# A change to a kernel

A Trainium2 kernel in raw Bass. Each change is traced through the code before it is run; then its result is given, and at the end why.

## The inputs

From the reference program:

~~~python
kernel_name = 'mk_gnn_preln_d4_gnn_r64_c71d2c'
~~~

The reference program's inputs, by name, type and shape:

~~~text
x: float32 [100000, 128]
src: int32 [50000]
dst: int32 [50000]
edge_attr_64: float32 [50000, 64]
edge_weight: float32 [50000]
L0_gnn_W1: float32 [320, 256]
L0_gnn_b1: float32 [256]
L0_gnn_W2: float32 [256, 128]
L0_gnn_b2: float32 [128]
L1_gnn_W: float32 [128, 128]
L1_gnn_b: float32 [128]
L2_gnn_W1: float32 [128, 512]
L2_gnn_b1: float32 [512]
L2_gnn_W2: float32 [512, 128]
L2_gnn_b2: float32 [128]
L3_gnn_W: float32 [128, 128]
L3_gnn_b: float32 [128]
~~~

## The kernel

This version passes the check below. Parts that the changes do not touch are left out, as marked.

~~~python
import concourse.bass as bass
from concourse import mybir
from contextlib import ExitStack
F32 = mybir.dt.float32
F32R = mybir.dt.float32r
I32 = mybir.dt.int32
ALU = mybir.AluOpType
ACT = mybir.ActivationFunctionType
AX = mybir.AxisListType
D = 128
N = 100000
E = 50000
NODE_TURNS = -(-N // 512)
# ... lines 14 to 24 left out
TILES = WINDOW // 128
# ... lines 26 to 31 left out
class Turn:
# ... lines 33 to 35 left out
    def slot(self, d=2):
        assert self.stride % d == 0
        return self.const % d
    def use(self, d=2):
        return self.const // d if self.i is None else i_times(self.i, self.stride // d) + self.const // d
# ... lines 41 to 52 left out
        def at(k):
            if i is None and not 0 <= const - k < part.count:
                return None
            return Turn(i, const - k, 0 if i is None else unroll)
# ... lines 57 to 64 left out
def wait_past(eng, sem, value):
    if not isinstance(value, int) or value > 0:
        eng.wait_ge(sem, value)
class Steps:
    def __init__(self, eng, sem, per_turn):
        self.eng, self.sem, self.per_turn, self.turn, self.done = eng, sem, per_turn, None, 0
    def begin(self, turn):
        self.turn, self.done = turn, 0
    def inc(self, instruction):
        self.done += 1
        instruction.then_inc(self.sem, 1)
    def wait(self):
        self.eng.wait_ge(self.sem, self.turn.n * self.per_turn + self.done)
    def end(self):
        assert self.done == self.per_turn, (self.done, self.per_turn)
def build(nc, x, src, dst, ea, ew, m1_w1, m1_b1, m1_w2, m1_b2, l1_w, l1_b, g_w1, g_b1, g_w2, g_b2, l3_w, l3_b, out):
    ctx = ExitStack()
    def sb(name, shape, dt=F32):
        return ctx.enter_context(nc.sbuf_tensor(name, shape, dt))
    def sem(name):
        return ctx.enter_context(nc.semaphore(name))
    def dram(name, shape, dt=F32):
        return nc.dram_tensor(name, shape, dt, kind="Internal").ap()
    with ctx:
# ... lines 89 to 136 left out
        win_w = sb("win_w", [128, NODE_TURNS, TILES])
# ... lines 138 to 157 left out
        dinv = sb("dinv", [128, 4 * NODE_TURNS])
        rows = sb("rows", [128, 2, 8, 128])
        xn = sb("xn", [128, 8, 128])
        xw = sb("xw", [128, 2, 4, 128])
# ... lines 162 to 171 left out
        stats = sb("stats", [128, 8, 6])
        mv = sb("mv", [128, 2, 8, 2])
        sd = sb("sd", [128, 2, 8])
        rstd = sb("rstd", [128, 2, 8])
        nmr = sb("nmr", [128, 2, 8])
        cnt = sb("cnt", [128, 4])
        off = sb("off", [128, 4])
        off2 = sb("off2", [128, 4])
        hTs, hTd = sb("hTs", [128, 512]), sb("hTd", [128, 512])
        eT = sb("eT", [64, 512])
        ehid = sb("ehid", [128, 2, 512])
        mout = sb("mout", [128, 2, 4, 128])
        dout = sb("dout", [128, 2, 4, DW])
        na = sb("na", [128, 4, 512])
        nb = sb("nb", [128, 4, 4 * DW])
        nt = sb("nt", [128, 4, 512])
        no = sb("no", [128, 4, 512])
        ntmp = sb("ntmp", [128, 2, 512])
        nT = sb("nT", [128, 2, 512])
        nhid = sb("nhid", [128, 4, 512])
        nstats = sb("nstats", [128, 4, 6])
        nmv = sb("nmv", [128, 2, 4, 2])
        nsd = sb("nsd", [128, 2, 8])
# ... lines 195 to 201 stand in the diff
        zero_ready = sem("zero_set")
        d1_row_ready = sem("d1_row_set")
        ready = sem("constants_ready")
        loads = sem("constants_loaded")
        pad_ready = sem("pad_index_set")
        lists_in = sem("lists_in")
        lists_float = sem("lists_float")
        lists_out = sem("lists_out")
        spare_set = sem("spare_group_set")
        tables = sem("tables_loaded")
        x1_set = sem("x1_set")
        dummies_set = sem("dummy_rows_set")
        targets_set = sem("d1_and_s3_set")
        gates = sem("pool_gates")
        sp_gates = sem("sp_gates")
        tables_f = sem("tables_float")
# ... lines 218 to 222 left out
        class Edge:
            def __init__(self, tag, norm=True, lead=False):
                self.gidx_ready = sem(f"{tag}_gidx_ready")
                self.loaded = [sem(f"{tag}_loaded{u}") for u in range(4)]
                self.gathered = self.loaded[0:2]
# ... lines 228 to 231 left out
                self.summed = sem(f"{tag}_summed")
# ... lines 233 to 237 left out
                if norm:
                    self.var_ready = sem(f"{tag}_var_ready")
                    self.sd_ready = sem(f"{tag}_sd_ready")
                    self.norm_ready = sem(f"{tag}_norm_ready")
                    self.xn_ready = sem(f"{tag}_xn_ready")
        node_loaded = [sem(f"node_loaded{u}") for u in range(4)]
        node_stored = [sem(f"node_stored{u}") for u in range(4)]
        class Flow:
# ... lines 246 to 250 left out
            def loaded(self, t):
                return self.loads_before + self.loads * (t.use(4) + 1)
            def slot_stored(self, t):
                return self.stores_before + self.stores * t.use(4)
        class Node(Flow):
            def __init__(self, tag, loads, stores, after, own):
                super().__init__(loads, stores, after)
                self.result = sem(f"{tag}_result")
                self.inputs_read = sem(f"{tag}_inputs_read") if "inputs" in own else self.result
# ... lines 260 to 265 left out
        mlp, wag, gc1, gc2, gra = Edge("mlp", lead=True), Edge("wag", lead=True), Edge("gc1", norm=False), Edge("gc2", norm=False), Edge("gra")
        n_x2 = Node("n_x2", 2, 3, None, ("inputs", "dve"))
        n_gcn = Node("n_gcn", 1, 2, n_x2, ("inputs", "turn"))
        n_x3 = Node("n_x3", 2, 1, n_gcn, ("dve",))
        n_out = Node("n_out", 2, 1, n_x3, ("turn", "dve"))
        class Windowed(Flow):
            def __init__(self, e, n, loads, stores, after):
                super().__init__(loads, stores, after)
                self.e, self.n = e, n
                self.gidx_ready, self.gathered = e.gidx_ready, e.loaded
                self.eq_ready, self.summed, self.sums_out = e.eq_ready, e.summed, e.out_ready
                self.result = n.result
        w_x2 = Windowed(wag, n_x2, 1, 2, None)
        w_gcn = Windowed(gc1, n_gcn, 1, 1, w_x2)
        w_x3 = Windowed(gc2, n_x3, 2, 1, w_gcn)
        w_out = Windowed(gra, n_out, 1, 1, w_x3)
        ea_loaded = [sem(f"ea_loaded{u}") for u in range(2)]
        turned = sem("mlp_turned")
        turned_out = sem("mlp_turned_out")
        hid_psum = sem("mlp_hidden")
        hid_out = sem("mlp_hidden_out")
        msg_psum = sem("mlp_messages")
        msg_high = sem("mlp_messages_high")
# ... lines 289 to 295 stand in the diff
        product = sem("window_product")
        bias_rows_zeroed = sem("bias_rows_zeroed")
        win_iotas = sem("window_iotas")
        below_steps = sem("edges_below_steps")
        window_lists_set = sem("window_lists_set")
        window_block_set = sem("window_blocks_set")
        counted = sem("edges_below_counted")
        counts_psum = sem("edges_below_summed")
        start_steps = sem("window_start_steps")
        blocks_out = sem("blocks_out")
        blocks_in = sem("window_blocks_gathered")
        win_psum = sem("window_tables_transposed")
        win_out = sem("window_tables_copied")
        xw_ready = sem("wag_weighted_rows")
        aggT_psum = sem("wag_sums_transposed")
        aggT_out = sem("wag_sums_copied")
        x2_ready = sem("x2_ready")
        x2_norm = sem("x2_norm_ready")
        x2_norm_steps = sem("x2_norm_steps")
        nsd_ready = sem("x2_sd_ready")
# ... lines 316 to 327 left out
        def row4(t):
            return t[:, :].rearrange("p (a f) -> p a f", a=1).to_broadcast([128, 4, 128])
        def each4(t, n):
            return t[:, bass.ds(n * 4, 4)].rearrange("p (s a) -> p s a", a=1).to_broadcast([128, 4, 128])
# ... lines 332 to 350 left out
        def rows4(t):
            return rows[:, :, :, :].rearrange("p u (v s) f -> p (u v) s f", s=4)[:, t.slot(4), :, :]
        def xn2(t):
            return xn[:, 4 * t.slot():4 * t.slot() + 4, :]
        def window_lists(buf):
            return buf[0:HALF, :, :].rearrange("g u f -> g (u f)")[:, 0:3 * WINDOW]
        def win(tab, t):
            return tab[:, bass.ds(t.n, 1), :].rearrange("p a s -> p (a s)")
        block = ctx.enter_context(nc.Block())
        @block.sync
        def _(sp):
# ... lines 362 to 372 left out
            consts += [(to[:, :], of.rearrange("(a n) -> a n", a=1).to_broadcast([128, 128]))
# ... lines 374 to 402 left out
            def load_idx_row(e, of, t):
                wait_past(sp, e.row_read, t.n - 1)
                sp.dma_start(idx_row[:, t.slot(), :], of[bass.ds(t.n * 512, 512)].rearrange("(a n) -> a n", a=1).to_broadcast([128, 512]))\
# ... lines 406 to 434 left out
            def node_io(flow, inputs_read, ins, outs, sums=None):
                def step(at):
                    new = at(0)
                    if new:
                        if sums and new.first():
                            sp.wait_ge(sums.scattered, 64 * EDGE_TURNS)
                        wait_past(sp, inputs_read, new.n - 3)
                        for of, buf in ins:
                            sp.dma_start(buf[:, new.slot(4), 0:4 * of.shape[1]], nodes(of, new.n)).then_inc(node_loaded[new.slot(4)], 16)
                    for to, buf, result, lag in outs:
                        old = at(lag)
                        if old:
                            sp.wait_ge(result, old.n + 1)
# ... lines 448 to 452 left out
            def stored(flow):
                def wait():
                    for u in range(4):
                        sp.wait_ge(node_stored[u], flow.stores_done)
                return wait
# ... lines 458 to 460 left out
            passes(sp, set_targets, [
                (x1_whole, node_io(w_x2, n_x2.inputs_read, [(x1, na)], [(x2, nt, x2_ready, 4), (h2, no, n_x2.result, 6)])),
                (stored(w_x2), node_io(w_gcn, n_gcn.inputs_read, [(h2, na)], [(z2, no, n_gcn.result, 6)])),
                (stored(w_gcn), node_io(w_x3, n_x3.result, [(z2, na), (x2, nb)], [(x3, no, n_x3.result, 4)])),
                (stored(w_x3), node_io(w_out, n_out.result, [(x3, na)], [(out, no, n_out.result, 4)])),
                (stored(w_out), None),
            ], [
                (row_slots_free(mlp), idx_rows(wag),
                 node_io(n_x2, n_x2.inputs_read, [(x1, na), (d1, nb)],
                         [(x2, nt, x2_ready, 4), (h2, no, n_x2.result, 4), (s2, no, n_x2.result, 4)], wag)),
                (row_slots_free(wag), idx_rows(gc1),
                 node_io(n_gcn, n_gcn.inputs_read, [(s2, na)], [(z2, no, n_gcn.result, 4), (t2, no, n_gcn.result, 4)], gc1)),
                (row_slots_free(gc1), idx_rows(gc2), node_io(n_x3, n_x3.result, [(x2, na), (t2, nb)], [(x3, no, n_x3.result, 4)], gc2)),
                (row_slots_free(gc2), idx_rows(gra), node_io(n_out, n_out.result, [(x3, na), (s3, nb)], [(out, no, n_out.result, 4)], gra)),
# ... lines 475 to 477 left out
        def _(pool):
# ... lines 479 to 503 left out
            def edge_step(e, of, tiles, rows_read, to, buf, lag, target_set):
                def step(at):
                    new, old = at(0), at(lag)
                    if new:
                        gate((e.gidx_ready, new.n + 1), (rows_read, new.n - 1))
                        for s in range(tiles):
                            pool.indirect_dma_start(rows[:, new.slot(), s, :], None, of,
                                                    bass.IndirectOffsetOnAxis(ap=gidx[:, new.slot(), s:s + 1], axis=0))\
                                .then_inc(e.gathered[new.slot()], 16)
# ... lines 513 to 523 left out
            def gather_window_blocks():
                gate((blocks_out, 64), (window_block_set, 2))
                for h, buf in enumerate((na, nt)):
# ... lines 527 to 533 left out
            step, lag = edge_step(mlp, x, 8, mlp.xn_ready, x1, mout, 5, [(x1_set, 32), (dummies_set, 80)])
            run(pool, Part(EDGE_TURNS, lag, step))
            def whole(flow):
                def wait():
                    for u in range(4):
                        gate((node_stored[u], flow.stores_done))
                return wait
            def gathers(w, of, rows_read):
                def step(at):
                    t = at(0)
                    gate((w.gidx_ready, t.n + 1), (rows_read, t.n - 3))
                    for s in range(TILES):
                        pool.indirect_dma_start(rows4(t)[:, s, :], None, of,
                                                bass.IndirectOffsetOnAxis(ap=wgidx[:, t.slot(4), s:s + 1], axis=0))\
                            .then_inc(w.gathered[t.slot(4)], 16)
# ... lines 549 to 553 left out
            passes(pool, nothing, [
                (x1_whole, gathers(w_x2, x1, wag.xn_ready)),
                (whole(w_x2), gathers(w_gcn, h2, split_ready)),
                (whole(w_gcn), gathers(w_x3, z2, gc2.summed)),
                (whole(w_x3), gathers(w_out, x3, gra.xn_ready)),
            ], [
                (x1_whole, batches(wag, x1, wag.xn_ready, d1, dout, [(targets_set, 32 * EDGE_TURNS)])),
# ... lines 561 to 565 left out
        def _(dve):
# ... lines 567 to 615 left out
            V.scalar_tensor_tensor(out=over[:, :], in0=block_f[:, :], scalar=float(BLOCK), in1=start[:, :, 1],
                                   op0=ALU.mult, op1=ALU.subtract).then_inc(start_steps, 1)
# ... lines 618 to 625 left out
            V.tensor_copy(d1_row[:, :, 0:D], l1b[:, :].rearrange("p (a f) -> p a f", a=1).to_broadcast([128, 8, D])).then_inc(d1_row_ready, 1)
# ... lines 627 to 639 left out
            for of, to in ((na, nb), (nt, no)):
# ... lines 641 to 643 left out
            for h in range(2):
                for tab in (win_src, win_dst, win_w):
# ... lines 646 to 653 left out
            def cols(t, n):
                return t[:, bass.ds(n * 4, 4)]
            def copy_cols(to, of):
                return V.tensor_scalar(to, of, 1.0, None, ALU.mult)
            def set_gidx(e, n, slot, tabs):
                for j, tab in enumerate(tabs):
                    ins = V.tensor_scalar(gidx[:, slot, 4 * j:4 * j + 4], cols(tab, n), float(N - 1), None, ALU.min)
                ins.then_inc(e.gidx_ready, 1)
            def set_next_gidx(e, new, tabs):
                wait_past(dve, e.gathered[1 - new.slot()], 64 * len(tabs) * (new.use() + new.slot()))
                set_gidx(e, new.n + 1, 1 - new.slot(), tabs)
            def row_stats(steps, count, rows_of, st, mean_var, between=None):
                for s in range(count):
                    steps.inc(V.bn_stats(st[:, s, :], rows_of(s)))
                steps.wait()
                between()
                for s in range(count):
                    ins = V.bn_aggr(mean_var[:, s, :], st[:, s, :])
                return ins
            def scale_and_bias(e, steps, t, count):
                dve.wait_ge(e.sd_ready, t.n + 1)
                steps.inc(V.reciprocal(rstd[:, t.slot(), 0:count], sd[:, t.slot(), 0:count]))
                steps.wait()
                V.scalar_tensor_tensor(out=nmr[:, t.slot(), 0:count], in0=mv[:, t.slot(), 0:count, 0], scalar=-1.0,
                                       in1=rstd[:, t.slot(), 0:count], op0=ALU.mult, op1=ALU.mult).then_inc(e.norm_ready, 1)
# ... lines 679 to 684 left out
            def leaders(steps, t):
                for s in range(4):
                    steps.inc(V.scalar_tensor_tensor(out=junk[:, s, :], in0=idx_row[:, t.slot(), :],
                                                     scalar=key[:, t.slot(), s:s + 1], in1=rank[:, s, :],
                                                     op0=ALU.is_equal, op1=ALU.mult, accum_out=cnt[:, s:s + 1]))
                steps.inc(V.tensor_tensor(off[:, :], dummy_f[:, :], key[:, t.slot(), :], ALU.subtract))
                steps.wait()
                steps.inc(V.scalar_tensor_tensor(out=off2[:, :], in0=cnt[:, :], scalar=LATER, in1=off[:, :], op0=ALU.is_ge, op1=ALU.mult))
                steps.wait()
# ... lines 694 to 697 left out
            def mlp_step(at):
# ... lines 699 to 705 left out
                if new:
                    steps.begin(new)
                    dve.wait_ge(mlp.gathered[new.slot()], 128 * (new.use() + 1))
                    row_stats(steps, 8, lambda s: rows[:, new.slot(), s, :], stats, mv[:, new.slot(), :, :],
                              lambda: t and lead_key(t)).then_inc(mlp.var_ready, 1)
                elif t:
                    lead_key(t)
                if t:
                    dve.wait_ge(mlp.row_loaded[t.slot()], 16 * (t.use() + 1))
                    wait_past(dve, mlp.summed, t.n - 1)
                    lead.wait()
                    equalities(t).then_inc(mlp.eq_ready, 1)
                if new:
                    scale_and_bias(mlp, steps, new, 8)
                    steps.end()
                if t:
# ... lines 722 to 725 left out
                    lead.end()
            def lead_key(t):
                lead.begin(t)
                lead.inc(copy_cols(key[:, t.slot(), :], cols(src_f, t.n)))
# ... lines 730 to 735 left out
            def wag_step(at):
                new, old = at(0), at(1)
                if new:
                    wsteps.begin(new)
                    set_next_gidx(wag, new, (src_f,))
                if old:
                    wlead.begin(old)
                    wait_past(dve, wag.scattered, 64 * (old.n - 1))
                    leaders(wlead, old).then_inc(wag.sidx_ready, 1)
                    wlead.inc(V.tensor_scalar(dout[:, old.slot(), :, D], cnt[:, :], 1.0, None, ALU.add))
                    dve.wait_ge(wag.sidx_ready, old.n + 1)
                    copy_cols(cols(leader, old.n), sidx[:, old.slot(), :]).then_inc(wag.row_read, 1)
                    wlead.end()
                if new:
                    dve.wait_ge(wag.gathered[new.slot()], 64 * (new.use() + 1))
                    row_stats(wsteps, 4, lambda s: rows[:, new.slot(), s, :], stats, mv[:, new.slot(), :, :],
                              lambda: wsteps.inc(copy_cols(key[:, new.slot(), :], cols(dst_f, new.n)))).then_inc(wag.var_ready, 1)
                if old:
                    wait_past(dve, aggT_psum, old.n)
                    dve.wait_ge(wag.xn_ready, old.n + 1)
                    V.tensor_tensor(xw[:, 0, :, :], xn[:, 0:4, :], each4(w_f, old.n), ALU.mult).then_inc(xw_ready, 1)
                if new:
                    dve.wait_ge(wag.row_loaded[new.slot()], 16 * (new.use() + 1))
                    wait_past(dve, wag.summed, new.n - 1)
                    wsteps.wait()
                    equalities(new).then_inc(wag.eq_ready, 1)
                    scale_and_bias(wag, wsteps, new, 4)
                    wsteps.end()
            wsteps = Steps(dve, wag.dve, 4 + 1 + 1)
            wlead = Steps(dve, wag.dve_lead, 6 + 1)
            xsteps = Steps(dve, n_x2.dve, 4)
            xsteps2 = Steps(dve, x2_norm_steps, 3)
            def x2_step(at):
                new, old = at(0), at(1)
                if new:
                    s, s4 = new.slot(), new.slot(4)
                    xsteps.begin(new)
                    dve.wait_ge(node_loaded[s4], n_x2.loaded(new))
                    wait_past(dve, node_stored[s4], n_x2.slot_stored(new))
                    V.tensor_tensor(by4(nt[:, s4, :]), by4(na[:, s4, :]), by4(nb[:, s4, :])[:, :, 0:D], ALU.add)\
                        .then_inc(x2_ready, 1)
                    dve.wait_ge(x2_ready, new.n + 1)
                    row_stats(xsteps, 4, lambda k: nt[:, s4, 128 * k:128 * k + 128], nstats, nmv[:, s, :, :],
                              lambda: V.tensor_copy(degree[:, s, :], by4(nb[:, s4, :])[:, :, D])).then_inc(n_x2.inputs_read, 1)
                    xsteps.end()
                if old:
                    x2_scale(old)
            def x2_scale(t):
                s = t.slot()
                xsteps2.begin(t)
                dve.wait_ge(nsd_ready, t.n + 1)
                wait_past(dve, n_x2.result, t.n - 1)
                xsteps2.inc(V.reciprocal(nrsd[:, s, :], nsd[:, s, :]))
                xsteps2.wait()
                xsteps2.inc(V.tensor_tensor(nrstd[:, s, :], nrsd[:, s, 0:4], nrsd[:, s, 4:8], ALU.mult))
                xsteps2.inc(copy_cols(cols(dinv, t.n), nrsd[:, s, 4:8]))
                xsteps2.wait()
                V.scalar_tensor_tensor(out=nnmr[:, s, :], in0=nmv[:, s, :, 0], scalar=-1.0, in1=nrstd[:, s, :],
                                       op0=ALU.mult, op1=ALU.mult).then_inc(x2_norm, 1)
                xsteps2.end()
            def plain_edges(e, norm):
                psteps = Steps(dve, e.dve, 1 + (5 if norm else 0))
                def step(at):
                    t, old = at(0), at(1)
                    if old:
                        wait_past(dve, e.scattered, 64 * (old.n - 1))
                        copy_cols(sidx[:, old.slot(), :], cols(leader, old.n)).then_inc(e.sidx_ready, 1)
                    if not t:
                        return
                    def keys():
                        psteps.inc(copy_cols(key[:, t.slot(), :], cols(dst_f, t.n)))
                    psteps.begin(t)
                    set_next_gidx(e, t, (src_f,))
                    if norm:
                        dve.wait_ge(e.gathered[t.slot()], 64 * (t.use() + 1))
                        row_stats(psteps, 4, lambda s: rows[:, t.slot(), s, :], stats, mv[:, t.slot(), :, :], keys).then_inc(e.var_ready, 1)
                    else:
                        keys()
                    dve.wait_ge(e.row_loaded[t.slot()], 16 * (t.use() + 1))
                    wait_past(dve, e.summed, t.n - 1)
                    psteps.wait()
                    equalities(t).then_inc(e.eq_ready, 1)
                    if norm:
                        scale_and_bias(e, psteps, t, 4)
                    dve.wait_ge(e.eq_ready, t.n + 1)
                    dve.sem_inc(e.row_read, 1)
                    psteps.end()
                return Part(EDGE_TURNS, 1, step)
            def gcn_step(at):
                new, mid, old = at(0), at(1), at(2)
                if new:
# ... lines 827 to 829 left out
                    V.tensor_tensor(by4(nt[:, s4, :]), by4(na[:, s4, :]), each4(dinv, new.n), ALU.mult)\
                        .then_inc(n_gcn.inputs_read, 1)
# ... lines 832 to 835 left out
            def z2_out(flow, t):
# ... lines 837 to 839 left out
                V.tensor_tensor(by4(no[:, s4, :]), by4(bank[5][:, :]), each4(dinv, t.n), ALU.mult).then_inc(n_gcn.result, 1)
# ... lines 841 to 846 left out
            def x3_step(at):
                t, s4 = at(0), at(0).slot(4)
                x3steps.begin(t)
                dve.wait_ge(node_loaded[s4], n_x3.loaded(t))
                x3steps.inc(V.tensor_tensor(by4(ntmp[:, 0, :]), by4(nb[:, s4, 0:512]), each4(dinv, t.n), ALU.mult))
                x3steps.wait()
                x3steps.inc(V.tensor_tensor(by4(ntmp[:, 1, :]), by4(ntmp[:, 0, :]), row4(gb2), ALU.add))
                x3steps.wait()
                wait_past(dve, node_stored[s4], n_x3.slot_stored(t))
                V.scalar_tensor_tensor(out=no[:, s4, :], in0=ntmp[:, 1, :], scalar=0.0, in1=na[:, s4, :],
                                       op0=ALU.max, op1=ALU.add).then_inc(n_x3.result, 1)
                x3steps.end()
            osteps = Steps(dve, n_out.dve, 1)
            def out_step(at):
                t = at(1)
                if t:
                    s4 = t.slot(4)
                    osteps.begin(t)
                    dve.wait_ge(n_out.product, t.n + 1)
                    osteps.inc(V.tensor_tensor(by4(ntmp[:, 0, :]), by4(bank[1][:, :]), row4(l3b), ALU.add))
                    osteps.wait()
                    wait_past(dve, node_stored[s4], n_out.slot_stored(t))
                    V.scalar_tensor_tensor(out=no[:, s4, :], in0=ntmp[:, 0, :], scalar=0.0, in1=na[:, s4, :],
                                           op0=ALU.max, op1=ALU.add).then_inc(n_out.result, 1)
                    osteps.end()
# ... lines 872 to 878 left out
            def window_gidx(w, n, slot):
                V.tensor_scalar(wgidx[:, slot, :], win_src[:, bass.ds(n, 1), :].rearrange("p a s -> p (a s)"), float(N - 1), None, ALU.min)\
                    .then_inc(w.gidx_ready, 1)
            def next_window_gidx(w, t):
                slot = (t.slot(4) + 3) % 4
                wait_past(dve, w.gathered[slot], 16 * TILES * (t.use(4) + (t.slot(4) > 0)))
                window_gidx(w, t.n + 3, slot)
            def one_hot(w, t):
                wait_past(dve, w.summed, t.n - 1)
                for s in range(TILES):
                    ins = V.tensor_scalar(eq[:, t.slot(), s, :].bitcast(F32R), node_no[:, :], win(win_key, t)[:, s:s + 1], None, ALU.is_equal)
                ins.then_inc(w.eq_ready, 1)
            def window_stats(w, steps, t):
                dve.wait_ge(w.gathered[t.slot(4)], 16 * TILES * (t.use(4) + 1))
                row_stats(steps, TILES, lambda s: rows4(t)[:, s, :], stats, mv[:, t.slot(), :, :],
                          lambda: next_window_gidx(w, t)).then_inc(w.e.var_ready, 1)
# ... lines 895 to 915 stand in the diff
                    dve.wait_ge(node_loaded[s4], w_x2.loaded(four))
# ... lines 917 to 926 stand in the diff
                    if at(0):
                        next_window_gidx(w, at(0))
                    if at(eq_lag):
                        one_hot(w, at(eq_lag))
                    node_last(at)
                return Part(NODE_TURNS, lag, step)
            def w_gcn_first(at):
                if at(6):
                    z2_out(w_gcn, at(6))
                if at(5):
                    hidden_half(at(5))
                if at(1):
                    t = at(1)
                    split.begin(t)
                    dve.wait_ge(w_gcn.gathered[t.slot(4)], 16 * TILES * (t.use(4) + 1))
                    wait_past(dve, gc1.summed, t.n - 1)
                    split.inc(V.tensor_scalar(high[:, t.slot(), 0:TILES, :].bitcast(F32R), rows4(t)[:, 0:TILES, :], 1.0, None, ALU.mult))
                    split.wait()
                    V.tensor_tensor(low[:, t.slot(), 0:TILES, :].bitcast(F32R), rows4(t)[:, 0:TILES, :], high[:, t.slot(), 0:TILES, :], ALU.subtract)\
                        .then_inc(split_ready, 1)
                    split.end()
            split = Steps(dve, split_steps, 1)
            gsteps = Steps(dve, gc1.dve, 1)
            def w_gcn_last(at):
                t = at(3)
                if t:
                    s4 = t.slot(4)
                    gsteps.begin(t)
                    dve.wait_ge(gc1.summed, t.n + 1)
                    dve.wait_ge(node_loaded[s4], w_gcn.loaded(t))
                    gsteps.inc(V.tensor_tensor(ntmp[:, t.slot(), :], na[:, s4, :], bank[6 + t.slot()][:, :], ALU.add))
                    gsteps.wait()
                    V.tensor_tensor(by4(nt[:, s4, :]), by4(ntmp[:, t.slot(), :]), each4(dinv, t.n), ALU.mult).then_inc(n_gcn.inputs_read, 1)
                    gsteps.end()
            w3steps = Steps(dve, n_x3.dve, 1)
            def w_x3_last(at):
                t = at(2)
                if t:
                    s4 = t.slot(4)
                    dve.wait_ge(gc2.summed, t.n + 1)
                    dve.wait_ge(node_loaded[s4], w_x3.loaded(t))
                    copy_cols(dinv_x3[:, s4, :], cols(dinv, t.n))
# ... lines 969 to 971 left out
                if t:
                    scaled, biased = nT[:, t.slot(), :], nhid[:, t.slot(), :]
                    s4 = t.slot(4)
                    w3steps.begin(t)
                    dve.wait_ge(gc2.out_ready, t.n + 1)
                    wait_past(dve, n_x3.result, t.n - 1)
                    w3steps.inc(V.tensor_tensor(by4(biased), by4(scaled), row4(gb2), ALU.add))
                    w3steps.wait()
                    wait_past(dve, node_stored[s4], w_x3.slot_stored(t))
                    V.scalar_tensor_tensor(out=no[:, s4, :], in0=biased, scalar=0.0, in1=nb[:, s4, 0:512],
                                           op0=ALU.max, op1=ALU.add).then_inc(n_x3.result, 1)
                    w3steps.end()
            w4steps = Steps(dve, gra.dve, TILES)
            w4steps2 = Steps(dve, gra_scale_steps, 1)
            def w_out_step(at):
                new, one, two, four = at(0), at(1), at(2), at(4)
                if one:
                    w4steps2.begin(one)
                    scale_and_bias(gra, w4steps2, one, TILES)
                    w4steps2.end()
                if new:
                    w4steps.begin(new)
                    window_stats(w_out, w4steps, new)
                    w4steps.end()
                if two:
                    one_hot(w_out, two)
                    dve.wait_ge(gra.xn_ready, two.n + 1)
                    V.tensor_tensor(low[:, two.slot(), 0:TILES, :].bitcast(F32R), xn2(two)[:, 0:TILES, :],
                                    high[:, two.slot(), 0:TILES, :], ALU.subtract).then_inc(out_split, 1)
                if four:
                    s4 = four.slot(4)
                    dve.wait_ge(node_loaded[s4], w_out.loaded(four))
                    dve.wait_ge(n_out.product, four.n + 1)
                    wait_past(dve, node_stored[s4], w_out.slot_stored(four))
                    V.scalar_tensor_tensor(out=no[:, s4, :], in0=bank[2 + four.slot()][:, :], scalar=0.0, in1=na[:, s4, :],
                                           op0=ALU.max, op1=ALU.add).then_inc(n_out.result, 1)
            x1_whole = lambda: dve.wait_ge(mlp.scattered, 64 * EDGE_TURNS)
            passes(dve, nothing, [
                (start_windows(w_x2, x1_whole), Part(NODE_TURNS, 5, w_x2_step)),
# ... lines 1011 to 1013 left out
            ], [
                (sums_landed(mlp, wag), Part(EDGE_TURNS, 1, wag_step), Part(NODE_TURNS, 1, x2_step)),
                (sums_landed(wag, gc1), plain_edges(gc1, False), Part(NODE_TURNS, 2, gcn_step)),
# ... lines 1017 to 1020 left out
        def _(act):
            S = nc.scalar
# ... lines 1023 to 1027 left out
            def root(e, t, count):
                act.wait_ge(e.var_ready, t.n + 1)
                S.activation(sd[:, t.slot(), 0:count], mv[:, t.slot(), 0:count, 1], ACT.Sqrt, bias=eps_c[:, :]).then_inc(e.sd_ready, 1)
            def normalise(e, t, count, func, to=xn, of=None):
                of = rows[:, t.slot(), :, :] if of is None else of
                act.wait_ge(e.norm_ready, t.n + 1)
                for s in range(count):
                    ins = S.activation(to[:, s, :], of[:, s, :], func, bias=nmr[:, t.slot(), s:s + 1],
                                       scale=rstd[:, t.slot(), s:s + 1])
                ins.then_inc(e.xn_ready, 1)
            def sums_out(e, t, of, to):
                act.wait_ge(e.summed, t.n + 1)
                wait_past(act, e.scattered, 64 * (t.n - 1))
                S.activation(to[:, t.slot(), :, 0:D], by4(of[:, :]), ACT.Copy).then_inc(e.out_ready, 1)
            def mlp_step(at):
                if at(3):
                    act.wait_ge(msg_psum, at(3).n + 1)
                    wait_past(act, mlp.summed, at(3).n - 1)
                    S.activation(high[:, at(3).slot(), :, :].bitcast(F32R), by4(bank[5][:, :]), ACT.Copy).then_inc(msg_high, 1)
                if at(0):
                    root(mlp, at(0), 8)
                if at(2):
                    for c in range(2):
                        act.wait_ge(hid_psum, 2 * at(2).n + c + 1)
                        S.activation(ehid[:, c, :], bank[3 + c][:, :], ACT.Relu, bias=b1c[:, c:c + 1]).then_inc(hid_out, 1)
                if at(1):
                    for j, (to, of, func) in enumerate(((hTs, bank[0], ACT.Relu), (hTd, bank[1], ACT.Relu), (eT, bank[2], ACT.Copy))):
                        act.wait_ge(turned, 3 * at(1).n + j + 1)
                        p = 64 if j == 2 else 128
                        S.activation(to[:, :], of[0:p, :], func).then_inc(turned_out, 1)
# ... lines 1058 to 1062 left out
            def wag_step(at):
                if at(0):
                    root(wag, at(0), 4)
                if at(1):
                    act.wait_ge(aggT_psum, at(1).n + 1)
                    S.activation(hTs[:, :], bank[0][:, :], ACT.Copy).then_inc(aggT_out, 1)
                if at(0):
                    wait_past(act, xw_ready, at(0).n)
                    normalise(wag, at(0), 4, ACT.Relu)
                if at(1):
                    sums_out(wag, at(1), bank[1], dout)
            def h2_step(at):
                if at(0):
                    x2_roots(at(0))
                if at(1):
                    h2_out(n_x2, at(1))
            def x2_roots(t):
                s = t.slot()
                act.wait_ge(n_x2.inputs_read, t.n + 1)
                S.activation(nsd[:, s, 0:4], nmv[:, s, :, 1], ACT.Sqrt, bias=eps_c[:, :])
                S.activation(nsd[:, s, 4:8], degree[:, s, :], ACT.Sqrt, bias=1.0).then_inc(nsd_ready, 1)
            def h2_out(flow, t):
                s, s4 = t.slot(), t.slot(4)
                act.wait_ge(x2_norm, t.n + 1)
                wait_past(act, node_stored[s4], flow.slot_stored(t))
                for k in range(4):
                    f = slice(128 * k, 128 * k + 128)
                    ins = S.activation(no[:, s4, f], nt[:, s4, f], ACT.Relu, bias=nnmr[:, s, k:k + 1], scale=nrstd[:, s, k:k + 1])
                ins.then_inc(n_x2.result, 1)
            def plain_out(e):
                return lambda at: at(0) and sums_out(e, at(0), bank[6 + at(0).slot()], mout)
            def gcn_step(at):
                t = at(0)
                act.wait_ge(n_gcn.turned, t.n + 1)
                S.activation(nT[:, 0, :], bank[0][:, :], ACT.Copy).then_inc(n_gcn.turned_out, 1)
                hidden_half(t)
            def hidden_half(t):
                for c in range(2):
                    act.wait_ge(ghid_psum, 4 * t.n + c + 1)
                    S.activation(nhid[:, c, :], bank[1 + c][:, :], ACT.Relu, bias=gb1[:, c:c + 1]).then_inc(ghid_act, 1)
            def gra_step(at):
                if at(0):
                    root(gra, at(0), 4)
                    wait_past(act, gra.summed, at(0).n)
                    normalise(gra, at(0), 4, ACT.Relu)
                if at(1):
                    sums_out(gra, at(1), bank[6], mout)
            def out_step(at):
                t = at(0)
                act.wait_ge(n_out.turned, t.n + 1)
                S.activation(nT[:, t.slot(), :], bank[0][:, :], ACT.Copy).then_inc(n_out.turned_out, 1)
            def sumsT_out(w, t):
                act.wait_ge(w.summed, t.n + 1)
                S.activation(nT[:, t.slot(), :], bank[t.slot()][:, :], ACT.Copy).then_inc(w.sums_out, 1)
            def w_x2_step(at):
                if at(3):
                    sumsT_out(w_x2, at(3))
                if at(0):
# ... lines 1121 to 1134 stand in the diff
                if at(6):
                    h2_out(w_x2, at(6))
            def w_gcn_step(at):
                if at(5):
                    hidden_half(at(5))
                if at(4):
                    act.wait_ge(n_gcn.turned, at(4).n + 1)
                    S.activation(nT[:, at(4).slot(), :], bank[0][:, :], ACT.Copy).then_inc(n_gcn.turned_out, 1)
            def w_x3_step(at):
                t = at(3)
                if t:
                    act.wait_ge(own_added, t.n + 1)
                    wait_past(act, n_x3.result, t.n - 1)
                    for k in range(4):
                        f = slice(128 * k, 128 * k + 128)
                        ins = S.activation(nT[:, t.slot(), f], ntmp[:, t.slot(), f], ACT.Copy, scale=dinv_x3[:, t.slot(4), k:k + 1])
                    ins.then_inc(gc2.out_ready, 1)
            def w_out_step(at):
# ... lines 1153 to 1156 left out
                if at(1):
                    wait_past(act, gra.summed, at(1).n - 1)
                    for s in range(TILES):
                        if s == 0:
                            act.wait_ge(gra.norm_ready, at(1).n + 1)
                        for to in (high[:, at(1).slot(), s, :].bitcast(F32R), xn2(at(1))[:, s, :]):
                            ins = S.activation(to, rows4(at(1))[:, s, :], ACT.Relu, bias=nmr[:, at(1).slot(), s:s + 1],
                                               scale=rstd[:, at(1).slot(), s:s + 1])
                    ins.then_inc(gra.xn_ready, 1)
# ... lines 1166 to 1181 left out
        def _(pe):
# ... lines 1183 to 1224 left out
            def mlp_step(at):
# ... lines 1226 to 1234 left out
                if t1:
                    pe.wait_ge(ea_loaded[t1.slot()], 16 * (t1.use() + (2 if last_turn(t1) else 1)))
                    pe.wait_ge(mlp.xn_ready, t1.n + 1)
# ... lines 1238 to 1243 left out
                if t4:
# ... lines 1245 to 1247 left out
                    split_sums(bank[6], t4, 4).then_inc(mlp.summed, 1)
# ... lines 1249 to 1258 left out
            def wag_step(at):
                t = at(0)
                if t:
                    pe.wait_ge(xw_ready, t.n + 1)
                    pe.wait_ge(wag.eq_ready, t.n + 1)
                    wait_past(pe, aggT_out, t.n)
                    for s in range(4):
                        ins = T.matmul(bank[0][:, :], xw[:, 0, s, :], eq[:, t.slot(), s, :], start=(s == 0), stop=(s == 3))
                    ins.then_inc(aggT_psum, 1)
                    pe.wait_ge(aggT_out, t.n + 1)
                    wait_past(pe, wag.out_ready, t.n)
# ... lines 1270 to 1272 left out
                    ins.then_inc(wag.summed, 1)
            def plain_sums(e):
                def step(at):
                    t = at(0)
                    if t:
                        pe.wait_ge(e.gathered[t.slot()], 64 * (t.use() + 1))
                        pe.wait_ge(e.eq_ready, t.n + 1)
                        wait_past(pe, e.out_ready, t.n - 1)
                        batch_sums(bank[6 + t.slot()], lambda s: rows[:, t.slot(), s, :], t.slot()).then_inc(e.summed, 1)
                return step
            def gcn_step(at):
                new, old = at(0), at(1)
                if new:
                    pe.wait_ge(n_gcn.inputs_read, new.n + 1)
                    wait_past(pe, n_gcn.turned_out, new.n)
                    turn_rows(bank[0], lambda s: nt[:, new.slot(4), 128 * s:128 * s + 128]).then_inc(n_gcn.turned, 1)
# ... lines 1289 to 1293 left out
            def second_product(t):
                pe.wait_ge(ghid_act, 2 * t.n + 2)
                pe.wait_ge(ghid_dve, 2 * t.n + 2)
                wait_past(pe, n_gcn.result, t.n)
# ... lines 1298 to 1305 left out
            def gra_step(at):
                t = at(0)
                if t:
                    pe.wait_ge(gra.xn_ready, t.n + 1)
                    pe.wait_ge(gra.eq_ready, t.n + 1)
                    wait_past(pe, gra.out_ready, t.n)
                    batch_sums(bank[6], lambda s: xn[:, s, :], t.slot()).then_inc(gra.summed, 1)
            def out_step(at):
# ... lines 1314 to 1318 left out
                if old:
                    pe.wait_ge(n_out.turned_out, old.n + 1)
                    wait_past(pe, n_out.result, old.n)
# ... lines 1322 to 1325 left out
            def product_of(t, weight, bias, done):
                for s in range(4):
                    f = slice(128 * s, 128 * s + 128)
                    T.matmul(bank[2 + t.slot()][:, f], nT[:, t.slot(), f], weight[:, :], start=True, stop=False)
# ... lines 1330 to 1336 left out
            def w_x2_step(at):
                t = at(2)
                if t:
                    pe.wait_ge(wag.eq_ready, t.n + 1)
                    pe.wait_ge(xw_ready, t.n + 1)
                    sumsT(w_x2, t, xw[:, t.slot(), :, :])
# ... lines 1343 to 1346 left out
                    ins.then_inc(w_x2.summed, 1)
                if at(3):
                    pe.wait_ge(w_x2.sums_out, at(3).n + 1)
                    wait_past(pe, n_x2.inputs_read, at(3).n - 1)
                    product_of(at(3), l1wT, 0, product)
            def sums(to, t):
                for q in range(4):
                    f = slice(128 * q, 128 * q + 128)
                    for s in range(TILES):
                        ins = T.matmul(to[:, f], eq[:, t.slot(), s, f], rows4(t)[:, s, :], start=(s == 0), stop=(s == TILES - 1))
                return ins
            def w_gcn_step(at):
# ... lines 1359 to 1362 left out
                if at(2):
# ... lines 1364 to 1366 left out
                    wait_past(pe, n_gcn.inputs_read, t.n - 1)
                    split_sums(bank[6 + t.slot()], t, TILES).then_inc(gc1.summed, 1)
                if at(4):
                    t = at(4)
                    pe.wait_ge(n_gcn.inputs_read, t.n + 1)
                    wait_past(pe, n_gcn.turned_out, t.n)
                    turn_rows(bank[0], lambda s: nt[:, t.slot(4), 128 * s:128 * s + 128]).then_inc(n_gcn.turned, 1)
                if at(5):
                    second_product(at(5))
            def w_x3_step(at):
                if at(1):
                    t = at(1)
                    pe.wait_ge(gc2.eq_ready, t.n + 1)
                    pe.wait_ge(w_x3.gathered[t.slot(4)], 16 * TILES * (t.use(4) + 1))
                    wait_past(pe, own_added, t.n - 1)
                    sums(bank[6 + t.slot()], t).then_inc(gc2.summed, 1)
            def w_out_step(at):
                t = at(2)
                if t:
# ... lines 1386 to 1391 left out
                    ins.then_inc(gra.summed, 1)
                if at(3):
                    pe.wait_ge(w_out.sums_out, at(3).n + 1)
                    wait_past(pe, n_out.result, at(3).n - 1)
# ... lines 1396 to 1428 left out
~~~

## The check

Each version is built for the chip and then run in the instruction-level simulator with its race detector on. The run must end, and the outputs must be finite and agree with the reference within bounds. A version can fail by a data race, a semaphore race, a deadlock, NaN or inf, wrong values, a read of memory that it has not written, or a refusal by the build. The simulator fills memory that was never written with NaN and refuses most reads of bytes that still belong to an earlier tile.

## Change 1, to the kernel above

~~~diff
--- before.py
+++ after.py
@@ -195,7 +195,6 @@
         nrsd = sb("nrsd", [128, 2, 8])
         nrstd = sb("nrstd", [128, 2, 4])
         nnmr = sb("nnmr", [128, 2, 4])
-        wcol = sb("wcol", [128, 2, TILES])
         dinv_x3 = sb("dinv_x3", [128, 4, 4])
         degree = sb("degree", [128, 2, 4])
         bank = [ctx.enter_context(nc.psum_tensor(f"bank{i}", [128, 512], F32)) for i in range(8)]
@@ -289,7 +288,6 @@
         msg_split = sem("mlp_messages_split")
         split_steps = sem("gcn_split_steps")
         split_ready = sem("gcn_rows_split")
-        weights_set = sem("window_weights_set")
         out_split = sem("out_rows_split")
         own_added = sem("x3_own_rows_added")
         gra_scale_steps = sem("gra_scale_steps")
@@ -895,21 +893,27 @@
             w1steps = Steps(dve, wag.dve, TILES)
             w1steps2 = Steps(dve, wag.dve_lead, 1)
             def w_x2_step(at):
-                new, one, two, four = at(0), at(1), at(2), at(4)
+                new, one, two, four, five = at(0), at(1), at(2), at(4), at(5)
                 if one:
+                    s = one.slot()
                     w1steps2.begin(one)
-                    scale_and_bias(wag, w1steps2, one, TILES)
+                    dve.wait_ge(wag.sd_ready, one.n + 1)
+                    w1steps2.inc(V.reciprocal(rstd[:, s, 0:TILES], sd[:, s, 0:TILES]))
+                if five:
+                    s5 = five.slot()
+                    xsteps2.begin(five)
+                    dve.wait_ge(nsd_ready, five.n + 1)
+                    xsteps2.inc(V.reciprocal(nrsd[:, s5, :], nsd[:, s5, :]))
+                if one:
+                    w1steps2.wait()
+                    V.scalar_tensor_tensor(out=nmr[:, s, 0:TILES], in0=mv[:, s, 0:TILES, 0], scalar=-1.0, in1=rstd[:, s, 0:TILES],
+                                           op0=ALU.mult, op1=ALU.mult).then_inc(wag.norm_ready, 1)
                     w1steps2.end()
-                if new:
-                    w1steps.begin(new)
-                    window_stats(w_x2, w1steps, new)
-                    w1steps.end()
-                if two:
-                    one_hot(w_x2, two)
-                    wait_past(dve, xw_ready, two.n - 1)
-                    V.tensor_scalar(wcol[:, two.slot(), 0:TILES], win(win_w, two), 1.0, None, ALU.mult).then_inc(weights_set, 1)
-                if at(5):
-                    x2_scale(at(5))
+                if five:
+                    xsteps2.wait()
+                    wait_past(dve, n_x2.result, five.n - 1)
+                    xsteps2.inc(V.tensor_tensor(nrstd[:, s5, :], nrsd[:, s5, 0:4], nrsd[:, s5, 4:8], ALU.mult))
+                    xsteps2.inc(copy_cols(cols(dinv, five.n), nrsd[:, s5, 4:8]))
                 if four:
                     s, s4 = four.slot(), four.slot(4)
                     xsteps.begin(four)
@@ -917,10 +921,39 @@
                     dve.wait_ge(product, four.n + 1)
                     wait_past(dve, node_stored[s4], w_x2.slot_stored(four))
                     V.tensor_tensor(nt[:, s4, :], na[:, s4, :], bank[2 + s][:, :], ALU.add).then_inc(x2_ready, 1)
+                if five:
+                    xsteps2.wait()
+                    V.scalar_tensor_tensor(out=nnmr[:, s5, :], in0=nmv[:, s5, :, 0], scalar=-1.0, in1=nrstd[:, s5, :],
+                                           op0=ALU.mult, op1=ALU.mult).then_inc(x2_norm, 1)
+                    xsteps2.end()
+                if new:
+                    w1steps.begin(new)
+                    dve.wait_ge(w_x2.gathered[new.slot(4)], 16 * TILES * (new.use(4) + 1))
+                    for k in range(TILES):
+                        w1steps.inc(V.bn_stats(stats[:, k, :], rows4(new)[:, k, :]))
+                if four:
                     dve.wait_ge(x2_ready, four.n + 1)
-                    row_stats(xsteps, 4, lambda k: nt[:, s4, 128 * k:128 * k + 128], nstats, nmv[:, s, :, :],
-                              lambda: V.tensor_copy(degree[:, s, :], bank[4 + s4][:, 0:8].rearrange("p (q a) -> p q a", a=2)[:, :, 0])).then_inc(n_x2.inputs_read, 1)
+                    for k in range(4):
+                        xsteps.inc(V.bn_stats(nstats[:, k, :], nt[:, s4, 128 * k:128 * k + 128]))
+                if new:
+                    w1steps.wait()
+                    next_window_gidx(w_x2, new)
+                    for k in range(TILES):
+                        ins = V.bn_aggr(mv[:, new.slot(), k, :], stats[:, k, :])
+                    ins.then_inc(wag.var_ready, 1)
+                    w1steps.end()
+                if four:
+                    xsteps.wait()
+                    V.tensor_copy(degree[:, s, :], bank[4 + s4][:, 0:8].rearrange("p (q a) -> p q a", a=2)[:, :, 0])
+                    for k in range(4):
+                        ins = V.bn_aggr(nmv[:, s, k, :], nstats[:, k, :])
+                    ins.then_inc(n_x2.inputs_read, 1)
                     xsteps.end()
+                if two:
+                    one_hot(w_x2, two)
+                    dve.wait_ge(wag.xn_ready, two.n + 1)
+                    weight = win(win_w, two).rearrange("p (s a) -> p s a", a=1).to_broadcast([128, TILES, 128])
+                    V.tensor_tensor(xw[:, two.slot(), 0:TILES, :], xn2(two)[:, 0:TILES, :], weight, ALU.mult).then_inc(xw_ready, 1)
             def plain_windows(w, node_first, node_last, lag, eq_lag=0):
                 def step(at):
                     node_first(at)
@@ -1121,14 +1154,6 @@
                     root(wag, at(0), TILES)
                 if at(5):
                     x2_roots(at(5))
-                if at(2):
-                    t = at(2)
-                    act.wait_ge(weights_set, t.n + 1)
-                    act.wait_ge(wag.xn_ready, t.n + 1)
-                    wait_past(act, wag.summed, t.n - 1)
-                    for s in range(TILES):
-                        ins = S.activation(xw[:, t.slot(), s, :], xn2(t)[:, s, :], ACT.Copy, scale=wcol[:, t.slot(), s:s + 1])
-                    ins.then_inc(xw_ready, 1)
                 if at(1):
                     wait_past(act, xw_ready, at(1).n - 1)
                     normalise(wag, at(1), TILES, ACT.Relu, xn2(at(1)), rows4(at(1)))
~~~

### Trace

1. Hunks in order.
 - Hunk 1 drops the SBUF tensor `wcol`.
 - Hunk 2 drops the semaphore `weights_set`.
 - Hunk 3 rewrites the DVE `w_x2_step`. The two `reciprocal` calls (`rstd`, `nrsd`) now stand at the front, each with its wait on `wag.sd_ready` or `nsd_ready`. The `nmr` and `nrstd`/`dinv` work follows.
 - Hunk 4 splits the statistics of `new` and `four` by hand, moves `nnmr`, and puts `one_hot` last. A DVE `tensor_tensor` into `xw` with a broadcast of `win_w` then increments `xw_ready`.
 - Hunk 5 removes the ACT block that wrote `xw` from `wcol`, with its waits on `weights_set`, `wag.xn_ready` and `wag.summed`.

2. Removed names. `wcol` and `weights_set` are used in the old DVE step and the old ACT block, and both uses go. No other printed line names them. SBUF use shrinks.

3. `xw` written by DVE. Does the slot still have a reader? PE reads `xw[:, t.slot(), :, :]` for turn t and then increments `w_x2.summed`, which is `e.summed` of `wag`. The removed wait was `wag.summed >= t.n - 1`. `one_hot(w_x2, two)` begins with `wait_past(dve, w.summed, t.n - 1)` on the same engine, just before the write. For turn 2 it asks for 1, so turn 0's product is done with slot 0. The write is ordered.

4. Operands of the multiply. `xn2(two)[:, 0:TILES, :]` is [128, TILES, 128] in SBUF. `win(win_w, two)` is [128, TILES], rearranged and broadcast to the same shape. Both inputs start at partition 0, so the Trainium skill's hazard of two SBUF inputs that start in different quadrants does not arise. `win_w` was already read by DVE through `win(win_w, two)` in the old code. The output is plain F32, as in the removed ACT write.

5. `xn` reuse. ACT waits `wait_past(act, xw_ready, at(1).n - 1)` before it normalises turn t. This asks that the multiplies through turn t-2 have completed, which covers slot t%2. For t=2 the value is 1. The increment now comes from the DVE multiply itself, the reader of `xn2`. Closed.

6. Step counts. `w1steps2` counts one `reciprocal`, against `per_turn` 1. `xsteps2` counts reciprocal, mult and copy: 3 against 3. `xsteps` counts 4 `bn_stats` against 4. `w1steps` counts TILES against TILES. The variable `s` is `one.slot()` until `nmr` is written, then `four.slot()` until `degree` and `nmv`. Neither use overlaps the other.

7. Same-engine reads. `nmr` reads `rstd` after `w1steps2.wait()`. `nrstd` reads `nrsd` after `xsteps2.wait()` at 1. `nnmr` reads `nrstd` after the wait at 3. `bn_aggr` reads `stats` after `w1steps.wait()` and `nstats` after `xsteps.wait()`. The `x2_ready` wait precedes the reads of `nt`. Each producer is waited for through its own completion increment.

8. Cross-engine order for the new wait on `wag.xn_ready`. At DVE step i, `two` is turn i-2 and asks for i-1. ACT produces that in its step i-1 through `normalise(at(1))`. That needs `norm_ready >= i-1`, incremented early in DVE step i-1, and `xw_ready >= i-3`, incremented in DVE step i-2. Before it, ACT step i-1 needs `var_ready >= i`, given in DVE step i-1. No cycle appears here.

9. The front wait on `wag.sd_ready`. At DVE step i it asks for i, given by `root(wag, turn i-1)` in ACT step i-1 on `var_ready >= i`, which DVE step i-1 raised. At i=5 it asks for 5, and `var_ready` stands at 5 after DVE step 4. Satisfied.

10. The front wait on `nsd_ready`. Does its producer depend on something later in the same DVE step? DVE first has `five` at step 5, as turn 0, and issues `dve.wait_ge(nsd_ready, five.n + 1)`, value 1. On ACT the only increment in this pass is in `x2_roots(at(5))`, and turn 0 comes there at ACT step 5. The order in that step is `sumsT_out(w_x2, at(3))`, then `root(wag, at(0), TILES)`, then `if at(5): x2_roots(at(5))`.

11. ACT step 5 by numbers.
 - `sumsT_out` for turn 2 asks for `summed >= 3`. PE gives that from `xw_ready` 3 and `eq_ready` 3, which DVE step 4 raised with `two` as turn 2. It passes.
 - `root` for turn 5 executes `act.wait_ge(e.var_ready, t.n + 1)`, value 6.
 - `var_ready` stands at 5, because DVE steps 0 to 4 gave one increment each.
 - The sixth increment is `ins.then_inc(wag.var_ready, 1)` under `if new:` in DVE step 5, and that line now stands after the `nsd_ready` wait.

12. Test for an escape. Before the change `window_stats`, with its `var_ready` increment, preceded `x2_scale(at(5))`, so `var_ready` reached 6 before DVE waited on `nsd_ready`. Now DVE waits for ACT's `x2_roots(0)`, and ACT cannot reach it past `root(5)`. The Trainium skill gives the ScalarE and VectorE queues as strict FIFO, so neither engine can pass its blocked instruction. No printed line increments `nsd_ready` elsewhere in this pass: `h2_step` belongs to the other list. NODE_TURNS is 196, so turn 5 exists and `at(0)` and `at(5)` are both present in that step. The values of `var_ready` and `nsd_ready` remain 5 and 0.

13. The earlier steps 0 to 4 have no `five`, and the traced accesses there are ordered. The choice of the windowed list at run time is made in lines left out; the windowed list stands first and is taken here as the one that runs. The cycle does not depend on timing: DVE waits on `nsd_ready >= 1`, ACT waits on `var_ready >= 6`, and each increment lies behind the other's wait. The forecast is a hang in the sixth step of the first windowed pass, before any output could be compared.

Verdict before the run: it deadlocks (chance of passing: 3 in 100).

### Result

The version deadlocked.

~~~text
DeadlockException: Deadlock detected!
simulate(): machine quiescent with 12 timeline(s) still parked — deadlock:
  Core 0: DVE waits for ACT, ACT waits for DVE.
  The program has branches, so an instruction said to be still to come may never run.
  Core 0: DVE is stuck at I-5053 (Reciprocal, kernel.py:906): x2_sd_ready (Sem251) is 0 and must be >= 1. ACT I-9453 (Activation, kernel.py:1116) would add 1, but comes 2 instructions after I-9450, where ACT is stuck; 27 more instructions would add to it.
  Core 0: ACT is stuck at I-9450 (Activation, kernel.py:1063): wag_var_ready (Sem159) is 5 and must be >= 6. DVE I-5078 (BNStatsAggregate, kernel.py:942) would add 1, but comes 18 instructions after I-5053, where DVE is stuck; 18 more instructions would add to it.
  Core 0: PL is stuck at I-2353 (RegisterAlu, just before kernel.py:544
~~~

## Trying a fix

Steps 10 to 12 found this cycle: DVE is stuck with `x2_sd_ready` at 0 of 1, ACT with `wag_var_ready` at 5 of 6. ACT must take `x2_roots(at(5))` before `root(wag, at(0), TILES)`; this keeps the front reciprocals that the change wants.

~~~diff
--- before.py
+++ after.py
@@ -1151,8 +1151,8 @@
                 if at(3):
                     sumsT_out(w_x2, at(3))
+                if at(5):
+                    x2_roots(at(5))
                 if at(0):
                     root(wag, at(0), TILES)
-                if at(5):
-                    x2_roots(at(5))
                 if at(1):
                     wait_past(act, xw_ready, at(1).n - 1)
~~~

In step i, `x2_roots` needs `inputs_read` i-4, which DVE raised in step i-1, so DVE's front wait is met before ACT asks for the new `var_ready`. `sumsT_out` before it also rests on DVE step i-1. Slot reuse of `nsd` is covered by the same `inputs_read` wait, and no count changes. The remaining risk is a second fault in the reordered DVE step or in a left-out line; the printed waits show none. Chance of passing: 88 in 100.

The patched version passed the check.

The run confirms that the cycle is gone and that no second fault hid behind it in the simulator; the patched version was not run on a chip. The swap cures the fault and keeps all of the change. It adds no wait: `inputs_read` for `x2_roots` comes from the DVE step before the one that raises `var_ready` for `root`. The "must" in the cause holds while DVE's `nsd_ready` wait stays in front.

## Why change 1 failed

Before the change, `window_stats` came before `x2_scale(at(5))`, so DVE issued the `var_ready` increment of a step before it waited for `nsd_ready`.

The deciding rule comes from the code and a skill page: two in-order engines each wait for an increment behind the other's wait. The Trainium skill calls the ScalarE and VectorE queues strict FIFO and lists unsatisfiable semaphore waits among the causes of hangs, so a chip would hang too (not run).

The trace in hindsight. The forecast of the trace was right, and steps 10 to 12 decided it. Step 13 took the windowed list as the one that runs although the choice is in left-out lines; the stuck instructions in `w_x2_step` and its `root` confirm it. The patched version, with this DVE code and only the ACT order changed, supports the closures of steps 3 to 9 in the simulator. It settles nothing about a chip.

To carry over. When a wait is moved ahead of other work, find its increment on the other engine and list every wait before it there. None of those may need, directly or through a third engine, an increment that now comes after the moved wait. In a software-pipelined step, check this from the first turn where both stages exist.
